# A change to a kernel

A Trainium2 kernel in raw Bass. Each change is traced through the code before it is run; then its result is given, and at the end why.

## The inputs

From the reference program:

~~~python
kernel_name = 'mk_vit_tower_postln_d2_tok_img1024_r4_194d34'
~~~

The reference program's inputs, by name, type and shape:

~~~text
x: float32 [8, 256, 64, 2]
L0_tok_log_dt: float32 [256]
L0_tok_inv_A_real: float32 [256, 64]
L0_tok_A_imag: float32 [256, 64]
L0_tok_B_ri: float32 [256, 64, 2]
L0_attn_Wqkv: float32 [256, 768]
L0_attn_Wout: float32 [256, 256]
L0_attn_head_scales: float32 [8]
L0_attn_head_dirs: float32 [8, 3]
L0_ffn_ln_g: float32 [256]
L0_ffn_ln_b: float32 [256]
L0_ffn_wq: float32 [256, 256]
L0_ffn_wk: float32 [256, 256]
L0_ffn_wv: float32 [256, 256]
L0_ffn_wo: float32 [256, 256]
L0_ffn_gate_w: float32 [8, 256]
L0_ffn_w1: float32 [8, 256, 1024]
L0_ffn_b1: float32 [8, 1024]
L0_ffn_w2: float32 [8, 1024, 256]
L0_ffn_b2: float32 [8, 256]
L1_attn_Wq: float32 [256, 128]
L1_attn_Wk: float32 [256, 128]
L1_attn_Wv: float32 [256, 256]
L1_attn_Wgk1: float32 [256, 16]
L1_attn_Wgk2: float32 [16, 128]
L1_attn_bgk2: float32 [128]
L1_attn_Wg: float32 [256, 256]
L1_attn_Wo: float32 [256, 256]
L1_attn_gw: float32 [64]
L1_ffn_W1: float32 [8, 256, 1024]
L1_ffn_b1: float32 [8, 1024]
L1_ffn_W2: float32 [8, 1024, 256]
L1_ffn_b2: float32 [8, 256]
L1_ffn_Wg: float32 [256, 8]
L1_ffn_bg: float32 [8]
~~~

## The kernel

This version passes the check below. Parts that the changes do not touch are left out, as marked.

~~~python
import numpy as np
from contextlib import ExitStack
import concourse.bass as bass
from concourse import mybir
fp32 = mybir.dt.float32
f32r = mybir.dt.float32r
bf16 = mybir.dt.bfloat16
i32 = mybir.dt.int32
u32 = mybir.dt.uint32
ALU = mybir.AluOpType
ACT = mybir.ActivationFunctionType
AX = mybir.AxisListType
P = 128
B, T, D = 8, 256, 256
N_STATE = 64
DC = D // P
LN_EPS = 1e-5
NEG = -1e30
class Counted:
    def __init__(self, eng, sem):
        self.eng, self.sem, self.n = eng, sem, 0
    def mark(self, ins):
        self.n += 1
        ins.then_inc(self.sem, 1)
        return ins
    def step(self, ins):
        self.mark(ins)
        self.eng.wait_ge(self.sem, self.n)
    def sync(self):
        if self.n:
            self.eng.wait_ge(self.sem, self.n)
class Weights:
    def __init__(self, nc, ctx, whole, io):
        def sb(name, shape):
            return ctx.enter_context(nc.sbuf_tensor(name, shape, fp32))
        def rows_view(ap):
            return ap.rearrange("(c p) n -> p c n", p=P)
        self.loaded = whole.enter_context(nc.semaphore("weights_loaded"))
# ... lines 39 to 50 left out
        def w_in(dst, src):
            self.loads.append((dst, src))
# ... lines 53 to 71 left out
def s4_tokens(nc, ctx, whole, x, log_dt, inv_a_real, a_imag, b_ri, h0, ident, xs, weights):
    CH, HF, NB, NA = B, T // P, 64, 4
    HP, NG = P, 4
    GT = HP // NG
    M = CH * NA
    J = P // M
    TI = GT // J
    def sb(name, shape, dt=fp32):
        return ctx.enter_context(nc.sbuf_tensor(name, shape, dt))
# ... lines 81 to 100 left out
    ps = [ctx.enter_context(nc.psum_tensor(f"s4_ps{i}", [P, 512], fp32)) for i in range(8)]
    def sem(n):
        return whole.enter_context(nc.semaphore(n))
    zero = sb("s4_zero", [P, D])
    loaded, x_loaded, zeroed, doubled = (sem(f"s4_{n}") for n in ("loaded", "x_loaded", "zeroed", "doubled"))
    prepared, transposed, columns = sem("s4_prepared"), sem("s4_transposed"), sem("s4_columns")
# ... lines 107 to 110 left out
    NLOAD = 4
    NT = 2 + 2 * CH
# ... lines 113 to 115 left out
    def cb_part(i):
        return cb[:, i].rearrange("p c f n -> p f c n")
# ... lines 118 to 136 left out
    with nc.Block() as block:
# ... lines 138 to 159 left out
        def _(pool):
            nc.gpsimd.memset(ident[:, :], 0.0).then_inc(constants, 1)
            pool.wait_ge(constants, 1)
            nc.gpsimd.affine_select(out=ident[:, :], in_=ident[:, :], compare_op=ALU.not_equal, fill=1.0,
# ... lines 164 to 171 left out
            s.step(g_.tensor_tensor(ct[0][:, :, :, :], xi, bi, ALU.mult))
            g_.tensor_tensor(cb_part(0), cb_part(0), ct[0][:, :, :, :], ALU.subtract).then_inc(prepared, 1)
            nc.gpsimd.memset(zero[:, :], 0.0).then_inc(constants, 1)
            pool.wait_ge(constants, 3)
            rows = xs.shape[0] // P
            pool.dma_start(xs.rearrange("(p r) d -> p r d", p=P),
                           zero[:, :].unsqueeze(1).to_broadcast([P, rows, D])).then_inc(zeroed, 16)
            pool.wait_ge(columns, 5)
            pool.wait_ge(squares, 1)
# ... lines 181 to 260 left out
            def negate(g):
                act.wait_ge(strides, g + 1)
                if g >= 2:
                    act.wait_ge(banks_full, g - 1)
                nc.scalar.mul(csn[g % 2][:, :, :, :], cs[g % 2][:, 1], -1.0).then_inc(negated, 1)
# ... lines 266 to 302 left out
class Signals:
    def __init__(self, nc, ctx, prefix):
        self.nc, self.ctx, self.prefix, self.all = nc, ctx, prefix, {}
    def __call__(self, name):
        if name not in self.all:
            self.all[name] = self.ctx.enter_context(self.nc.semaphore(f"{self.prefix}_{name}"))
        return self.all[name]
    def runs(self):
        numbers = sorted(x.num for x in self.all.values())
        starts = [n for n in numbers if n - 1 not in numbers]
        ends = [n + 1 for n in numbers if n + 1 not in numbers]
        return [range(a, b) for a, b in zip(starts, ends)]
def rsqrt_steps(s, v, x, y, a):
    s.step(v.tensor_scalar(y.bitcast(i32), x.bitcast(i32), 1, None, ALU.logical_shift_right))
    s.step(v.tensor_scalar(y.bitcast(i32), y.bitcast(i32), -1.0, float(0x5F3759DF), ALU.mult, ALU.add))
    for _ in range(3):
        s.step(v.scalar_tensor_tensor(a, y, -0.5, y, ALU.mult, ALU.mult))
        s.step(v.tensor_tensor(a, a, x, ALU.mult))
        s.step(v.scalar_tensor_tensor(y, a, 1.5, y, ALU.add, ALU.mult))
PAIRS = B // 2
NTB = 4
TOK = NTB * P
F0 = 1024
FT0 = F0 // P
E_IT = 2
NHG, DK, DV = 4, 32, 64
ST_LAG = 5
AV_LAG = ST_LAG + 1
MT_LAG = 1
PT_RING = 6
class Unit:
    def __init__(self, kind, pair, local, index, first):
        self.kind, self.pair, self.local, self.index = kind, pair, local, index
        self.causal = kind == "X0"
# ... lines 337 to 340 left out
        self.bb, self.head = local // self.heads, local % self.heads
        self.row = 32 * (self.head % 4)
        self.tile = self.head // 4
        self.lane = self.tile % 2
        self.n = self.head % 8
        self.group = index // 8
# ... lines 347 to 350 left out
class Plan:
    SPREAD = [(.95, .7, .6, True, "qs{0}0 qs{0}1"), (.95, .7, .6, False, "ks{0}0 ks{0}1"),
              (.95, .7, .6, False, "qs{0}2 qs{0}3"), (.95, .7, .6, False, "ks{0}2 ks{0}3")]
    STAGES = {
# ... lines 355 to 379 left out
    X_ORDER = (("X0", 0), ("X0", 1), 8, ("X1", 0), ("X0", 2), ("X1", 1), ("X0", 3), ("X1", 2), ("X1", 3), 9)
    ORDER = {"a": (("Y3", 0), ("Y3", 1), ("Y2", 0), ("Y2s", 0), ("Y3", 2), ("Y2", 1), ("Y2s", 1), ("Y3", 3), ("Y2", 2),
# ... lines 382 to 411 left out
    def side(self, stage):
        return "x" if stage in ("X0", "X1") else "a" if stage in ("Y3", "Y2", "Y2s") else "b"
    def needs(self, work):
        needs = {side: [[] for _ in slots] for side, slots in work.items()}
        def after(stage, p, k, then, q, n):
            if (stage, p) in self.start and (then, q) in self.start:
                needs[self.side(then)][self.start[then, q] + n].append((self.side(stage), self.start[stage, p] + k))
# ... lines 419 to 434 left out
    def schedule(self, work, needs):
# ... lines 436 to 450 left out
        at = {side: 0 for side in work}
# ... lines 452 to 455 left out
        while any(at[side] < len(work[side]) for side in work):
# ... lines 457 to 486 left out
            self.order.append(side)
            at[side] += 1
        self.length = max(pe_free, dve_free, act_free)
    def two(self, slot, lag):
        at = slot - lag
        return self.slots[at] if 0 <= at < len(self.slots) else ()
    def last(self, slot, lag):
        two = self.two(slot, lag)
        return two[1] if two else None
    def weave(self, x, a, b):
        streams = {"x": x, "a": a, "b": b}
        for side in self.order:
            next(streams[side])
class BankUses:
    def __init__(self, tickets):
        self.at, self.freed, self.fills = {}, [], []
        act, dve, fills = ({"a": 0, "b": 0} for _ in range(3))
        for side, _, name, p in tickets:
            more = self.evictions(name)
            act[side], dve[side] = act[side] + more[0], dve[side] + more[1]
            self.at[name, p] = len(self.freed)
            self.freed.append((side, act[side], dve[side]))
            fills[side] += 1
            self.fills.append((side, fills[side]))
    @staticmethod
    def evictions(name):
        if name.endswith("_t0") or name in ("q0", "q1", "v0", "v1", "w0", "w1", "u", "kt"):
            return 1, 0
        if name[0:2] in ("qs", "ks"):
            return 1 - int(name[3]) % 2, int(name[3]) % 2
        if name[0] == "n":
            return 1, 1
        if name[0:2] in ("up", "vg") or name in ("o0", "o1"):
            return 2, 0
        if name == "state":
            return 0, 2 * NHG
        return 0, 1
    def full(self, name, p):
        return self.fills[self.at[name, p]]
    def done(self, name, p):
        return self.freed[self.at[name, p]]
def main_loop(nc, ctx, whole, io, h0, x3, ident, weights):
    plan = Plan()
    uses = BankUses(plan.tickets)
    def sb(name, shape, dt=fp32, c=ctx):
        return c.enter_context(nc.sbuf_tensor(name, shape, dt))
    wt = weights
    gp, gq = sb("gp", [P, DC, 8, 3]), sb("gq", [P, DC, 8])
    identb = sb("identb", [P, P], bf16)
    mask_s, mask_t = sb("mask_s", [P, P], bf16), sb("mask_t", [P, P], bf16)
    mask_g = sb("mask_g", [P, P])
    onesr = sb("onesr", [P, T])
    row_of, head_rows = sb("row_of", [P, 32]), sb("head_rows", [P, 8])
    pick = sb("pick", [P, 4, P], f32r)
    spread = {k: sb("spread_" + k, [P, P], f32r) for k in ("q_hi", "q_lo", "k_hi", "k_lo")}
    PARTS = {"q_hi": (0, 2), "q_lo": (1, 3), "k_hi": (0, 3), "k_lo": (1, 2)}
    ha, ob = sb("ha", [P, NTB, D]), sb("ob", [P, NTB, D])
    yb = {s: sb("yb_" + s, [P, NTB, D]) for s in "ab"}
    tt = {s: sb("tt_" + s, [P, DC, TOK]) for s in "ab"}
    hb = [sb(f"hb{i}", [P, NTB, D]) for i in range(3)]
    heads_out = {k: sb("heads_" + k, [P, NTB, D]) for k in ("X0", "X1")}
    stats = {s: sb("stats_" + s, [P, NTB, 6]) for s in "ab"}
    mv = {s: sb("mv_" + s, [P, NTB, 2]) for s in "ab"}
    rs = {s: [sb(f"rs{i}_{s}", [P, 16]) for i in range(3)] for s in "ab"}
    qk0_, v0_ = sb("qk0", [P, 2, DC, TOK]), sb("v0", [P, NTB, 8, 64])
    q1, k1 = sb("q1", [P, 2, 8, T], f32r), sb("k1", [P, 2, 8, T], f32r)
    v1 = sb("v1", [P, 3, 2, D])
    vpad = sb("vpad", [P, 2, 2, 8, 32])
    pt = [sb(f"pt{i}", [P, 2, 2 * T]) for i in range(PT_RING // 2)]
    acc = [sb(f"acc{i}", [P, T]) for i in range(2)]
    mx = sb("mx", [P, 2, 3, 8])
    mx_hl = sb("mx_hl", [P, 2, 2, P], f32r)
    mrow = sb("mrow", [P, 2, T], f32r)
    rc = sb("rc", [P, 8])
    early = ExitStack()
# ... lines 562 to 579 left out
    scores_ps = ctx.enter_context(nc.psum_tensor("scores_ps", [P, 2, 512], fp32))
    turned_ps = ctx.enter_context(nc.psum_tensor("turned_ps", [P, 2, 512], fp32))
    ps = [scores_ps[:, 0, :], scores_ps[:, 1, :], turned_ps[:, 0, :], turned_ps[:, 1, :]] + \
        [ctx.enter_context(nc.psum_tensor(f"ps{i}", [P, 512], fp32)) for i in range(4, 8)]
    sg = Signals(nc, ctx, "m")
    constants, ready = sg("constants"), sg("ready")
    N_CONST = 13
    def w_slot(p, i):
        return wexp[:, i % 2, :], sg(f"w_in{i % 2}"), 16 * (2 * p + i // 2 + 1)
    HA_USES = [(s, p) for s, p in plan.ORDER["a"] if s in ("Y3", "Y2")]
    def ha_loaded(stage, p):
        return 32 * (HA_USES.index((stage, p)) + 1)
    def half_free(p, bb):
        return plan.base["X1", p - 1] + 32 * (bb + 1) if p else 0
    def filled(eng, name, p):
        side, n = uses.full(name, p)
        eng.wait_ge(sg("y_full_" + side), n)
    def acted(eng, name, p):
        side, n, _ = uses.done(name, p)
        eng.wait_ge(sg("y_act_" + side), n)
    def added(eng, name, p):
        side, _, n = uses.done(name, p)
        eng.wait_ge(sg("y_dve_" + side), n)
    def rows_view(ap):
        return ap.rearrange("(c p) n -> p c n", p=P)
# ... lines 605 to 608 left out
        def load_ha(i):
            p = HA_USES[i][1]
            for bb in range(2):
                sp.dma_start(ha[:, 2 * bb:2 * bb + 2, :],
                             h0[:, p + PAIRS * bb, :].rearrange("(k p) d -> p k d", p=P)).then_inc(sg("ha_in"), 16)
        def load_w(p, i):
            if 4 * p + i >= 2:
                q, k = divmod(4 * p + i - 2, 4)
                filled(sp, (f"up{k // 2}3", f"down{k // 2}1")[k % 2], q)
            dst, sem, _ = w_slot(p, i)
            name = ("L0_ffn_w1", "L0_ffn_w2")[i % 2]
            sp.dma_start(dst.rearrange("p (c n) -> p c n", n=(F0, D)[i % 2]),
                         rows_view(io[name][E_IT * p + i // 2])).then_inc(sem, 16)
        def load_b2(p):
            for e in range(E_IT):
                sp.dma_start(b2b[:, e, :], io["L0_ffn_b2"][E_IT * p + e].partition_broadcast(P))\
                    .then_inc(sg("b2_in"), 16)
        def pause(n):
            for _ in range(n):
                yield
        def x_stream():
            for s in range(len(plan.slots)):
                if s == plan.start["X0", 1] + 7 + AV_LAG:
                    sp.wait_ge(sg("av_done"), plan.base["X0", 1] + 16)
                    for i in range(2):
                        load_w(0, i)
                yield
        def next_ha(stage, p, last):
            i = HA_USES.index((stage, p)) + 1
            if i < len(HA_USES):
                filled(sp, last, p)
                load_ha(i)
        def a_stream():
            for stage, p in plan.ORDER["a"]:
                if stage == "Y3":
                    next_ha(stage, p, "h_t1")
                if stage == "Y2":
                    yield from pause(6)
                    next_ha(stage, p, "xn_t1")
                yield from pause(len(plan.STAGES[stage]) - (6 if stage == "Y2" else 0))
# ... lines 649 to 678 left out
    def _(pool):
        g = nc.gpsimd
        g.memset(onesr[:, :], 1.0).then_inc(constants, 1)
        g.tensor_copy(identb[:, :], ident[:, :]).then_inc(constants, 1)
        g.memset(mask_s[:, :], 0.0).then_inc(constants, 1)
        g.memset(mask_t[:, :], 0.0).then_inc(constants, 1)
# ... lines 685 to 688 left out
        g.memset(sd[:, :, :], 0.0).then_inc(constants, 1)
        g.memset(mx_hl[:, :, :, :].bitcast(fp32), 0.0).then_inc(constants, 1)
        pool.wait_ge(constants, 10)
        g.affine_select(out=mask_s[:, :], in_=mask_s[:, :], compare_op=ALU.is_ge, fill=NEG,
# ... lines 693 to 699 left out
        for buf in range(2):
            for kt in range(2):
                g.memset(vpad[:, buf, kt, :, 8:9], 1.0).then_inc(sg("ones_col"), 1)
        pool.wait_ge(sg("ones_col"), 6)
        ends = []
        for unit in plan.units:
# ... lines 706 to 708 left out
            if n >= 2:
                pool.wait_ge(sg("av_done"), ends[n - 2])
            if unit.head == 0:
                acted(pool, f"w{unit.bb}", unit.pair)
            for kt in range(2):
                last = g.tensor_copy(vpad[:, n % 2, kt, :, 0:8],
                                     v1[:, unit.third, kt, unit.head * 8:unit.head * 8 + 64]
                                     .rearrange("p (h d) -> p h d", d=8))
            last.then_inc(sg("padded"), 1)
            ends.append(unit.index + 8)
    @block.tensor
    def _(pe):
        mm, tr = nc.tensor.matmul, nc.tensor.transpose
        def x_slot(s):
            us, vs = plan.two(s, 0), plan.two(s, ST_LAG)
            if us:
                u = us[0]
                if u.causal and u.local == 0:
                    acted(pe, "q1", u.pair)
                    added(pe, "k1", u.pair)
                if not u.causal and u.head == 0:
                    acted(pe, f"ks{u.bb}2", u.pair)
                    added(pe, f"ks{u.bb}3", u.pair)
                if u.index:
                    pe.wait_ge(sg("s_max"), u.index // 2)
            if vs:
                if vs[0].index:
                    pe.wait_ge(sg("st_exp"), vs[0].index // 2)
                pe.wait_ge(sg("mrow"), vs[0].group + 1)
            for i in range(2):
                for n in range(2):
                    if vs:
                        scores_t(vs[n], i)
                    if us:
                        scores(us[n], i)
            for u in us:
                if u.causal:
                    mask_blocks(ps[u.index % 2], mask_s, "s_full")
            for v in vs:
                add_maxima(v)
            for v in vs:
                if v.causal:
                    mask_blocks(ps[2 + v.index % 2], mask_t, "st_full")
        def scores(u, qb):
            r, bank = slice(u.row, u.row + 32), ps[u.index % 2]
            if u.causal:
                c, qk = u.bb * T, qk0[u.pair]
                mm(bank[:, 0:P] if qb == 0 else bank[:, P:3 * P],
                   qk[r, 0, u.tile, c + qb * P:c + (qb + 1) * P], qk[r, 1, u.tile, c:c + (qb + 1) * P],
                   start=qb == 0, stop=False, skip_group_check=True)
                return
            last = mm(bank[:, qb * T:(qb + 1) * T], q1[r, u.bb, u.tile, qb * P:(qb + 1) * P],
                      k1[r, u.bb, u.tile, :], start=True, stop=True)
            if qb:
                last.then_inc(sg("s_full"), 1)
        def scores_t(v, kt):
            r, bank = slice(v.row, v.row + 32), ps[2 + v.index % 2]
            if v.causal:
                c, qk = v.bb * T, qk0[v.pair]
                mm(bank[:, 0:T] if kt == 0 else bank[:, T:3 * P], qk[r, 1, v.tile, c + kt * P:c + (kt + 1) * P],
                   qk[r, 0, v.tile, c + kt * P:c + T], start=kt == 0, stop=False, skip_group_check=True)
            else:
                mm(bank[:, kt * T:(kt + 1) * T], k1[r, v.bb, v.tile, kt * P:(kt + 1) * P], q1[r, v.bb, v.tile, :],
                   start=kt == 0, stop=False, skip_group_check=True)
        def add_maxima(v):
            r = slice(64 * (v.head % 2), 64 * (v.head % 2) + 64)
            bank, rows = ps[2 + v.index % 2], mrow[r, v.group % 2, :]
            which = pick[r, 2 * (v.head % 4 // 2) + v.lane, :]
            if v.causal:
                mm(bank[:, 0:T], which, rows, start=False, stop=False, skip_group_check=True)
                mm(bank[:, T:3 * P], which, mrow[r, v.group % 2, P:T], start=False, stop=False, skip_group_check=True)
            else:
                mm(bank[:, :].rearrange("p (k n) -> p k n", k=2), which, rows.unsqueeze(1).to_broadcast([64, 2, T]),
                   start=False, stop=True, skip_group_check=True).then_inc(sg("st_full"), 1)
        def mask_blocks(bank, mask, signal):
            mm(bank[:, :].rearrange("p (b k) -> p b k", b=2)[:, :, 0:P], identb[:, :],
               mask[:, :].unsqueeze(1).to_broadcast([P, 2, P]), start=False, stop=True,
               skip_group_check=True).then_inc(sg(signal), 1)
        norms_asked, rows_asked = [0], [0]
        def maxima_t(group):
            pe.wait_ge(sg("mx_split"), 2 * group + 2)
            if norms_asked[0]:
                pe.wait_ge(sg("norm"), norms_asked[0])
            if rows_asked[0]:
                pe.wait_ge(sg("mrow"), rows_asked[0])
            for qb in range(2):
                last = tr(ps[5][:, T + qb * P:T + (qb + 1) * P], mx_hl[:, group % 2, qb, :].bitcast(fp32), ident[:, :])
            last.then_inc(sg("mt_full"), 1)
            rows_asked[0] = group + 1
        def values(u):
            k = u.step
            if k:
                pe.wait_ge(sg("acc"), k)
            pe.wait_ge(sg("st_exp"), u.index // 2 + 1)
            if not u.causal:
                pe.wait_ge(sg("padded"), pads[u.group])
            elif u.local == 1:
                acted(pe, "v1", u.pair)
            for kt in range(2):
                for i in range(u.quad):
                    w = plan.units[u.index - u.quad + 1 + i]
                    rows = ps[4][i * w.vw:(i + 1) * w.vw]
                    data = pt[w.index // 2 % (PT_RING // 2)][:, w.index % 2, :]
                    if w.causal:
                        last = mm(rows[:, kt * P:T], v0[w.pair][:, 2 * w.bb + kt, w.head, :],
                                  data[:, 0:T] if kt == 0 else data[:, T:3 * P], start=kt == 0, stop=kt == 1)
                    else:
                        last = mm(rows[:, 0:T], vpad[:, (pads[w.group] - 1) % 2, kt, w.n, :],
                                  data[:, kt * T:(kt + 1) * T], start=kt == 0, stop=kt == 1)
            last.then_inc(sg("av_done"), u.quad)
        def outputs_t(u):
            pe.wait_ge(sg("acc"), u.step + 1)
            if norms_asked[0]:
                pe.wait_ge(sg("norm"), norms_asked[0])
            if rows_asked[0]:
                pe.wait_ge(sg("mrow"), rows_asked[0])
            for qb in range(2):
                last = tr(ps[5][:, qb * P:(qb + 1) * P], acc[u.step % 2][:, qb * P:(qb + 1) * P], ident[:, :])
            last.then_inc(sg("o_full"), 1)
            norms_asked[0] = u.step + 1
# ... lines 829 to 846 left out
        def take(name, p):
            n = uses.at[name, p]
            if n >= 2:
                side, act, dve = uses.freed[n - 2]
                if act:
                    pe.wait_ge(sg("y_act_" + side), act)
                if dve:
                    pe.wait_ge(sg("y_dve_" + side), dve)
            return ps[6 + n % 2]
        def evicted(name, p):
            side, act, dve = uses.done(name, p)
            if act:
                pe.wait_ge(sg("y_act_" + side), act)
            if dve:
                pe.wait_ge(sg("y_dve_" + side), dve)
        def transposes(src, name, p):
            for c in range(DC):
                bank = take(f"{name}{c}", p)
                for tb in range(NTB):
                    last = tr(bank[:, tb * P:(tb + 1) * P], src[:, tb, c * P:(c + 1) * P], ident[:, :])
                last.then_inc(sg("y_full_" + uses.full(name + "0", p)[0]), 1)
        def features(name, p, w, side, rows=P):
            bank = take(name, p)
            for c in range(DC):
                last = mm(bank[0:rows, :], w[:, c, :], tt[side][:, c, :], start=c == 0, stop=c == DC - 1)
            last.then_inc(sg("y_full_" + uses.full(name, p)[0]), 1)
        def tokens(name, p, w, n, side):
            bank = take(name, p)
            for tb in (2 * n, 2 * n + 1):
                for c in range(DC):
                    last = mm(bank[:, (tb % 2) * D:(tb % 2 + 1) * D], tt[side][:, c, tb * P:(tb + 1) * P], w[:, c, :],
                              start=c == 0, stop=c == DC - 1)
            last.then_inc(sg("y_full_" + uses.full(name, p)[0]), 1)
        def project(p, name, src, w, side):
            transposes(src, name + "_t", p)
            yield
            evicted(name + "_t0", p)
            evicted(name + "_t1", p)
            for n in range(2):
                tokens(f"{name}_{n}", p, w, n, side)
                yield
        def y3(p):
            pe.wait_ge(sg("ha_in"), ha_loaded("Y3", p))
            transposes(ha, "h_t", p)
            yield
            evicted("h_t0", p)
            evicted("h_t1", p)
            for name, t, part in (("q0", 0, 0), ("k0", 0, 1), ("q1", 1, 0), ("k1", 1, 1)):
                features(name, p, wt.wqkv0[:, :, part * D + t * P:part * D + (t + 1) * P], "a")
                yield
            for n in range(2):
                tokens(f"v{n}", p, wt.wqkv0[:, :, 2 * D:], n, "a")
                yield
# ... lines 900 to 931 left out
        def y2s(p):
            yield from spreading(p, 1)
# ... lines 934 to 968 left out
        def y1b(p):
# ... lines 970 to 979 left out
            evicted("u", p)
            mm(bank[:, :], wt.gwgk2[:, :], u1[:, :], start=True, stop=True).then_inc(sg("y_full_b"), 1)
            yield
            for tb in range(NTB):
# ... lines 984 to 1035 left out
        def a_stream():
            for stage, p in plan.ORDER["a"]:
                yield from {"Y3": y3, "Y2": y2, "Y2s": y2s}[stage](p)
        def b_stream():
            for stage, p in plan.ORDER["b"]:
                yield from {"Y1a": y1a, "Y1b": y1b}[stage](p)
# ... lines 1042 to 1044 left out
        pe.wait_ge(sg("b1_in"), 16)
        tr(ps[0][:, 0:8 * FT0], b1r[:, :], ident[0:8 * FT0, 0:8 * FT0]).then_inc(sg("b1_full"), 1)
        plan.weave(x_stream(), a_stream(), b_stream())
    @block.scalar
    def _(act):
        sc = nc.scalar
        def x_stream():
            for s in range(len(plan.slots)):
                u = plan.last(s, MT_LAG)
                if u and u.ends_group:
                    act.wait_ge(sg("mt_full"), u.group + 1)
                    if u.group >= 2:
                        act.wait_ge(sg("st_full"), 8 * (u.group - 1))
                    sc.copy(mrow[:, u.group % 2, :], ps[5][:, T:]).then_inc(sg("mrow"), 1)
                u = plan.last(s, AV_LAG + 1)
                if u and u.ends_quad:
                    act.wait_ge(sg("av_done"), u.index + 1)
                    if u.step >= 2:
                        act.wait_ge(sg("o_full"), u.step - 1)
                    sc.copy(acc[u.step % 2][:, :], ps[4][:, 0:T]).then_inc(sg("acc"), 1)
                vs = plan.two(s, ST_LAG)
                if vs:
                    v = vs[1]
                    act.wait_ge(sg("st_full"), v.index + 1)
                    if v.index >= PT_RING:
                        old = plan.units[v.index - PT_RING]
                        act.wait_ge(sg("av_done"), old.index - old.local % old.quad + old.quad)
                    wide = 3 * P if v.causal else 2 * T
                    sc.activation(pt[v.index // 2 % (PT_RING // 2)][:, :, 0:wide], turned_ps[:, :, 0:wide], ACT.Exp)\
                        .then_inc(sg("st_exp"), 1)
                yield
        def full(name, p):
            filled(act, name, p)
            return ps[6 + uses.at[name, p] % 2]
        def turned(name, p, side):
            sc.copy(tt[side][:, 0, :], full(name + "_t0", p)[:, :]).then_inc(sg("y_act_" + side), 1)
        def pause(n):
            for _ in range(n):
                yield
        def y3(p):
            turned("h", p, "a")
            yield
            if p >= 2:
                act.wait_ge(sg("st_full"), plan.base["X0", p - 1 - (p == 2)] + 16)
            for t in range(2):
                sc.copy(qk0[p][:, 0, t, :], full(f"q{t}", p)[:, :]).then_inc(sg("y_act_a"), 1)
# ... lines 1091 to 1115 left out
        def spreading(p, bb):
            if half_free(p, bb):
                act.wait_ge(sg("st_full"), half_free(p, bb))
            for j in (0, 2):
                for which, dst in (("q", q1), ("k", k1)):
                    sc.copy(dst[:, bb, j::4, :],
                            full(f"{which}s{bb}{j}", p)[:, :].rearrange("p (t n) -> p t n", t=2))\
                        .then_inc(sg("y_act_a"), 1)
                    yield
        def y2s(p):
            yield from spreading(p, 1)
# ... lines 1127 to 1144 left out
        def y1b(p):
# ... lines 1146 to 1172 left out
            sc.activation(yb["b"][:, :, :], yb["b"][:, :, :], ACT.Exp, scale=-1.0).then_inc(sg("g_gate"), 1)
            sc.copy(kT[:, :, :], full("kt", p)[:, 0:2 * P].rearrange("p (b k) -> p b k", b=2)).then_inc(sg("y_act_b"), 1)
            yield from pause(4)
            for bb in range(2):
# ... lines 1177 to 1184 left out
        def a_stream():
            for stage, p in plan.ORDER["a"]:
                yield from {"Y3": y3, "Y2": y2, "Y2s": y2s}[stage](p)
        def b_stream():
            for stage, p in plan.ORDER["b"]:
                yield from {"Y1a": y1a, "Y1b": y1b}[stage](p)
# ... lines 1191 to 1196 left out
        plan.weave(x_stream(), a_stream(), b_stream())
    @block.vector
    def _(dve):
        v = nc.vector
        s = Counted(dve, sg("prepared"))
        dve.wait_ge(wt.loaded, 16 * len(wt.loads))
        dve.wait_ge(constants, 10)
        wq = wt.wqkv0[:, :, 0:D].rearrange("p c (h k) -> p c h k", h=8)
        for c in range(DC):
            s.step(v.tensor_tensor(gp[:, c], wq[:, c, :, 0:3], wt.dirs[:, :, :], ALU.mult))
            s.step(v.tensor_reduce(gq[:, c, :], gp[:, c], AX.X, ALU.add))
            s.step(v.tensor_tensor(gq[:, c, :], gq[:, c, :], wt.hsc[:, :], ALU.mult))
            s.step(v.tensor_tensor(gp[:, c], wt.dirs[:, :, :],
                                   gq[:, c, :].unsqueeze(2).to_broadcast([P, 8, 3]), ALU.mult))
            s.step(v.tensor_scalar(wt.wqkv0[:, c, 0:D], wt.wqkv0[:, c, 0:D], 32 ** -0.5, None, ALU.mult))
            s.step(v.tensor_tensor(wq[:, c, :, 0:3], wq[:, c, :, 0:3], gp[:, c], ALU.add))
        s.step(v.tensor_scalar(wt.wq1[:, :, :], wt.wq1[:, :, :], 8 ** -0.5, None, ALU.mult))
        s.mark(v.tensor_reduce(row_of[:, :], ident[:, :].rearrange("p (j r) -> p r j", j=4), AX.X, ALU.add))
        for k in spread:
            s.mark(v.memset(spread[k][:, :].bitcast(fp32), 0.0))
        s.sync()
        s.mark(v.tensor_reduce(head_rows[:, :].rearrange("p (h e) -> p h e", h=4),
                               ident[:, :].rearrange("p (h e r) -> p h e r", h=4, r=2)[:, :, 0:2, :], AX.X, ALU.add))
        s.sync()
        s.mark(v.tensor_tensor(head_rows[:, 0:4], head_rows[:, 0:4], head_rows[:, 4:8], ALU.add))
        for k, parts in PARTS.items():
            for part in parts:
                s.mark(v.tensor_copy(spread[k][:, :].rearrange("p (h q d) -> p h q d", h=4, q=4)[:, :, part, :],
                                     row_of[:, :].rearrange("p (h d) -> p h d", h=4)))
        s.sync()
        for i in range(4):
            s.mark(v.tensor_scalar(pick[:, i, :], onesr[:, 0:P], head_rows[:, i:i + 1], None, ALU.mult))
        s.sync()
        dve.sem_inc(ready, 1)
        def x_stream():
            s = Counted(dve, sg("x_steps"))
            def maxima(us):
                u, blocks = us[0], 3 if us[0].causal else 2
                dve.wait_ge(sg("s_full"), u.index + 2)
                v.tensor_reduce(mx[:, u.group % 2, 0:blocks, u.n:u.n + 2].rearrange("p b n -> p n b"),
                                scores_ps[:, :, 0:blocks * (P if u.causal else T)]
                                .rearrange("p n (b k) -> p n b k", b=blocks),
                                AX.X, ALU.max, negate=True).then_inc(sg("s_max"), 1)
            def split(u):
                i = u.group % 2
                dve.wait_ge(sg("s_max"), u.index // 2 + 1)
                if u.causal:
                    s.step(v.tensor_tensor(mx[:, i, 1, :], mx[:, i, 1, :], mx[:, i, 2, :], ALU.min))
                if u.group >= 2:
                    dve.wait_ge(sg("mt_full"), u.group - 1)
                for b in range(2):
                    rows = mx_hl[:, i, b, :].rearrange("p (o h r) -> p r h o", o=2, h=2)
                    raw = mx[:, i, b, :].rearrange("p (e h o) -> p e h o", e=2, h=2)
                    s.mark(v.tensor_copy(rows[:, 0:4:2], raw))
                s.sync()
                for b in range(2):
                    rows = mx_hl[:, i, b, :].rearrange("p (o h r) -> p r h o", o=2, h=2)
                    raw = mx[:, i, b, :].rearrange("p (e h o) -> p e h o", e=2, h=2)
                    v.tensor_tensor(rows[:, 1:5:2], raw, rows[:, 0:4:2].bitcast(fp32), ALU.subtract)\
                        .then_inc(sg("mx_split"), 1)
            def normalise(u):
                dve.wait_ge(sg("o_full"), u.step + 1)
                q = u.quad
                h = u.head - q + 1
                o = ps[5][:, 0:2 * P].rearrange("p (b h w) -> p b h w", b=2, h=q)
                s.step(v.reciprocal(rc[:, 0:2 * q].rearrange("p (b h) -> p b h", b=2), o[:, :, :, u.dim]))
                if u.pair and u.local == q - 1:
                    filled(dve, "p0_t1" if u.causal else "p1_t1", u.pair - 1)
                v.tensor_tensor(heads_out[u.kind][:, 2 * u.bb:2 * u.bb + 2, h * u.dim:(h + q) * u.dim]
                                .rearrange("p b (h d) -> p b h d", h=q), o[:, :, :, 0:u.dim],
                                rc[:, 0:2 * q].rearrange("p (b h) -> p b h", b=2).unsqueeze(3)
                                .to_broadcast([P, 2, q, u.dim]), ALU.mult).then_inc(sg("norm"), 1)
            for t in range(len(plan.slots)):
                us = plan.two(t, 0)
                if us:
                    maxima(us)
                    if us[1].ends_group:
                        split(us[1])
                u = plan.last(t, AV_LAG + 2)
                if u and u.ends_quad:
# ... lines 1277 to 1279 left out
        def full(name, p):
            filled(dve, name, p)
            return ps[6 + uses.at[name, p] % 2]
        def pause(n):
            for _ in range(n):
                yield
        def turned(name, p, side):
            v.tensor_copy(tt[side][:, 1, :], full(name + "_t1", p)[:, :]).then_inc(sg("y_dve_" + side), 1)
        def normalised(side, dst, root):
            for tb in range(NTB):
                s.mark(v.tensor_scalar(dst[:, tb, :], yb[side][:, tb, :], mv[side][:, tb, 0:1], root[:, tb:tb + 1],
                                       ALU.subtract, ALU.mult))
            s.sync()
        def moments(side):
            s.sync()
            for tb in range(NTB):
                s.mark(v.bn_aggr(mv[side][:, tb, :], stats[side][:, tb, :]))
            s.sync()
            x_, y_, a_ = (r[:, 0:NTB] for r in rs[side])
            s.step(v.tensor_scalar(x_, mv[side][:, :, 1], LN_EPS, None, ALU.add))
            rsqrt_steps(s, v, x_, y_, a_)
        def statistics(side, blocks):
            for tb in blocks:
                s.mark(v.bn_stats(stats[side][:, tb, :], yb[side][:, tb, :]))
        def add_projection(name, p, n, resid, normed, side):
            v.tensor_tensor(yb[side][:, 2 * n:2 * n + 2, :],
                            full(f"{name}_{n}", p)[:, :].rearrange("p (b d) -> p b d", b=2),
                            resid[:, 2 * n:2 * n + 2, :], ALU.add).then_inc(sg("y_dve_" + side), 1)
            added(dve, f"{name}_{n}", p)
            if normed:
                statistics(side, (2 * n, 2 * n + 1))
        def signal(name):
            s.sync()
            dve.sem_inc(sg(name), 1)
        def y3(p):
            turned("h", p, "a")
            yield
            if p >= 2:
                dve.wait_ge(sg("st_full"), plan.base["X0", p - 1 - (p == 2)] + 16)
            for t in range(2):
                yield
                v.tensor_copy(qk0[p][:, 1, t, :], full(f"k{t}", p)[:, :]).then_inc(sg("y_dve_a"), 1)
                yield
            yield from pause(2)
        def y2(p):
# ... lines 1325 to 1348 left out
            for n in range(4):
                w, bank = "qk"[n % 2], full(f"n{n}", p)
                acted(dve, f"n{n}", p)
                v.tensor_tensor(nat[w + "_lo"][:, n // 2, :], bank[:, :], nat[w + "_hi"][:, n // 2, :].bitcast(fp32),
                                ALU.subtract).then_inc(sg("y_dve_a"), 1)
                yield
            yield from pause(2)
            yield from spreading(p, 0)
        def spreading(p, bb):
            if half_free(p, bb):
                dve.wait_ge(sg("st_full"), half_free(p, bb))
            for j in (1, 3):
                for which, dst in (("q", q1), ("k", k1)):
                    v.tensor_copy(dst[:, bb, j::4, :],
                                  full(f"{which}s{bb}{j}", p)[:, :].rearrange("p (t n) -> p t n", t=2))\
                        .then_inc(sg("y_dve_a"), 1)
                    yield
        def y2s(p):
            yield from spreading(p, 1)
# ... lines 1368 to 1481 left out
        def a_stream():
            for stage, p in plan.ORDER["a"]:
                yield from {"Y3": y3, "Y2": y2, "Y2s": y2s}[stage](p)
        def b_stream():
            for stage, p in plan.ORDER["b"]:
                yield from {"Y1a": y1a, "Y1b": y1b}[stage](p)
# ... lines 1488 to 1490 left out
def expert_mixture(nc, ctx, io, x3, xs, ys, out, ident):
    NTB = B * T // P
    E, F = 8, 1024
    FT = F // P
    GRP, NG = 4, NTB // 4
    TILES = xs.shape[0] // P
    HALF = F // 2
    KH = FT // 2
    XR = 4
    GR = 8
    def sb(name, shape, dt=fp32):
        return ctx.enter_context(nc.sbuf_tensor(name, shape, dt))
    sg = Signals(nc, ctx, "x")
# ... lines 1504 to 1507 left out
    raw = sb("x_raw", [P, 2, HALF])
# ... lines 1509 to 1515 left out
    before, ones = sb("x_before", [P, P]), sb("x_ones", [P, P])
    lo, pr, eq, oh1, oh2, both, sa, sc_ = (sb(f"x_{n}", [P, NTB, E])
                                          for n in ("lo", "pr", "eq", "oh1", "oh2", "both", "sa", "sc"))
# ... lines 1519 to 1526 left out
    ps = [ctx.enter_context(nc.psum_tensor(f"x_ps{i}", [P, 512], fp32)) for i in range(8)]
    with nc.Block() as block:
# ... lines 1529 to 1541 left out
            def load_tile(i):
                if i >= XR:
                    sp.wait_ge(sg("xt_full"), i - XR + 1)
                sp.dma_start(xt[:, i % XR, :], xs[i * P:(i + 1) * P, :]).then_inc(sg(f"xt_in{i % XR}"), 16)
# ... lines 1546 to 1585 left out
        def _(pe):
            mm, tr = nc.tensor.matmul, nc.tensor.transpose
            def group_t(g):
                pe.wait_ge(sg(f"x_in{g}"), 16)
                if g >= 2:
                    for c in range(DC):
                        pe.wait_ge(sg(f"xT{c}"), g - 1)
                for c in range(DC):
                    for k in range(GRP):
                        last = tr(ps[g % 2 * 2 + c][:, k * P:(k + 1) * P], acc[:, g * GRP + k, c * P:(c + 1) * P],
                                  ident[:, :])
                    last.then_inc(sg("xT_full"), 1)
            def scores(g):
                for c in range(DC):
                    pe.wait_ge(sg(f"xT{c}"), g + 1)
                for k in range(GRP):
                    tb = g * GRP + k
                    for c in range(DC):
                        last = mm(ps[4][:, tb * E:(tb + 1) * E], xTr[:, g % 2, c, k * P:(k + 1) * P], wg[:, c, :],
                                  start=c == 0, stop=c == DC - 1)
                last.then_inc(sg("scores_full"), 1)
            group_t(0)
            pe.wait_ge(sg("small"), 48)
            tr(ps[6][:, 0:E * FT], b1r[:, :], ident[0:E * FT, 0:E * FT]).then_inc(sg("b1_full"), 1)
            for g in range(NG):
                if g + 1 < NG:
# ... lines 1612 to 1616 left out
            mm(ps[5][:, 0:NTB * E], before[:, :], flat, start=True, stop=True)
            mm(ps[5][:, NTB * E:2 * NTB * E], ones[:, :], flat, start=True, stop=True).then_inc(sg("counts_full"), 1)
            def rows_t(i):
                pe.wait_ge(sg(f"xt_in{i % XR}"), 16 * (i // XR + 1))
                if i >= 2:
                    pe.wait_ge(sg("xtT"), i - 1)
                for c in range(DC):
                    last = tr(ps[6 + i % 2][:, c * P:(c + 1) * P], xt[:, i % XR, c * P:(c + 1) * P], ident[:, :])
                last.then_inc(sg("xt_full"), 1)
# ... lines 1626 to 1630 left out
            for i in range(TILES + 1):
                last_expert = expert
                if i < TILES:
                    expert = pe.value_load(te[0:1, i:i + 1], min_val=0, max_val=E - 1)
                    pe.wait_ge(sg("xtT"), i + 1)
                    if i:
                        pe.wait_ge(sg("raw"), 2 * i)
                    for h in range(2):
                        for c in range(DC):
# ... lines 1640 to 1653 left out
                if i < TILES:
                    for h in range(2):
                        pe.wait_ge(sg("raw"), 2 * i + h + 1)
                        for k in range(KH):
                            last = tr(ps[2 + h][:, k * P:(k + 1) * P], raw[:, h, k * P:(k + 1) * P], ident[:, :])
# ... lines 1659 to 1673 left out
            def rows_in(i):
                act.wait_ge(sg("xt_full"), i + 1)
                if i >= 2:
                    act.wait_ge(sg("up_full"), 2 * (i - 1))
                sc.copy(xtT[:, i % 2, :, :], ps[6 + i % 2][:, 0:D].rearrange("p (c t) -> p c t", c=DC))\
                    .then_inc(sg("xtT"), 1)
# ... lines 1680 to 1694 left out
        def _(dve):
# ... lines 1696 to 1698 left out
            def over(ap):
                return ap.unsqueeze(2).to_broadcast(shape)
# ... lines 1701 to 1710 left out
            s.step(v.tensor_reduce(m1[:, :], lo[:, :, :], AX.X, ALU.max))
            v.tensor_tensor(lo[:, :, :], lo[:, :, :], over(m1[:, :]), ALU.subtract).then_inc(sg("shifted"), 1)
            dve.wait_ge(sg("exps"), 1)
            s.step(v.tensor_reduce(m1[:, :], pr[:, :, :], AX.X, ALU.add))
# ... lines 1715 to 1727 left out
            v.tensor_tensor(both[:, :, :], oh1[:, :, :], oh2[:, :, :], ALU.add).then_inc(sg("both"), 1)
            v.tensor_tensor(m2[:, :], m2[:, :], m1[:, :], ALU.subtract).then_inc(sg("two"), 1)
            dve.wait_ge(sg("exps"), 2)
            s.step(v.tensor_scalar(m1[:, :], dd[:, :], 1.0, None, ALU.add))
# ... lines 1732 to 1767 left out
            for i in range(TILES + 1):
                if i < TILES:
                    for h in range(2):
                        dve.wait_ge(sg("up_full"), 2 * i + h + 1)
                        if i:
                            dve.wait_ge(sg("hT_full"), 2 * (i - 1) + h + 1)
                        v.tensor_copy(raw[:, h, :], ps[h][:, :]).then_inc(sg("raw"), 1)
                if i:
                    j = i - 1
# ... lines 1777 to 1782 left out
            for tb in range(1, NTB, 2):
# ... lines 1784 to 1794 left out
                if tb % GRP == GRP - 1:
# ... lines 1796 to 1803 left out
                    for k in range(g.start, g.stop):
                        v.tensor_scalar(acc[:, k, :], acc[:, k, :], mv[:, k, 0:1], rs[1][:, k % GRP:k % GRP + 1],
                                        ALU.subtract, ALU.mult).then_inc(sg("normed"), 1)
                    dve.wait_ge(sg("normed"), g.stop)
def two_layers(nc, io, out):
    h0 = nc.dram_tensor("h0", (T, B, D), fp32).ap()
    x3 = nc.dram_tensor("x3", (B, T, D), fp32).ap()
    TOP, E = 2, 8
    slots = ((TOP * B * T + E * (P - 1)) // P) * P
    xs = nc.dram_tensor("x_slots", (slots, D), fp32).ap()
    ys = nc.dram_tensor("y_slots", (slots, D), fp32).ap()
    with ExitStack() as whole:
        ident = whole.enter_context(nc.sbuf_tensor("ident", [P, P], fp32))
# ... lines 1817 to 1825 left out
_UNUSED = ("L0_ffn_gate_w",)
def kernel(**inputs):
# ... lines 1828 to 1831 left out
    for name, value in inputs.items():
# ... lines 1833 to 1838 left out
        io[name] = nc.dram_tensor(f"in_{name}", a.shape, mybir.dt.from_np(a.dtype), kind="ExternalInput").ap()
    out = nc.dram_tensor("out_h", (B, T, D), fp32, kind="ExternalOutput").ap()
# ... lines 1841 to 1843 left out
~~~

## The check

Each version is built for the chip and then run in the instruction-level simulator with its race detector on. The run must end, and the outputs must be finite and agree with the reference within bounds. A version can fail by a data race, a semaphore race, a deadlock, NaN or inf, wrong values, a read of memory that it has not written, or a refusal by the build. The simulator fills memory that was never written with NaN and refuses most reads of bytes that still belong to an earlier tile.

## Change 1, to the kernel above

~~~diff
--- before.py
+++ after.py
@@ -536,8 +536,8 @@
     mask_s, mask_t = sb("mask_s", [P, P], bf16), sb("mask_t", [P, P], bf16)
     mask_g = sb("mask_g", [P, P])
     onesr = sb("onesr", [P, T])
-    row_of, head_rows = sb("row_of", [P, 32]), sb("head_rows", [P, 8])
-    pick = sb("pick", [P, 4, P], f32r)
+    row_of, head_rows = sb("row_of", [P, 32]), sb("head_rows", [P, 2])
+    pick = sb("pick", [P, 2, P], f32r)
     spread = {k: sb("spread_" + k, [P, P], f32r) for k in ("q_hi", "q_lo", "k_hi", "k_lo")}
     PARTS = {"q_hi": (0, 2), "q_lo": (1, 3), "k_hi": (0, 3), "k_lo": (1, 2)}
     ha, ob = sb("ha", [P, NTB, D]), sb("ob", [P, NTB, D])
@@ -741,11 +741,11 @@
                         scores_t(vs[n], i)
                     if us:
                         scores(us[n], i)
+            for v in vs:
+                add_maxima(v)
             for u in us:
                 if u.causal:
                     mask_blocks(ps[u.index % 2], mask_s, "s_full")
-            for v in vs:
-                add_maxima(v)
             for v in vs:
                 if v.causal:
                     mask_blocks(ps[2 + v.index % 2], mask_t, "st_full")
@@ -771,14 +771,13 @@
                 mm(bank[:, kt * T:(kt + 1) * T], k1[r, v.bb, v.tile, kt * P:(kt + 1) * P], q1[r, v.bb, v.tile, :],
                    start=kt == 0, stop=False, skip_group_check=True)
         def add_maxima(v):
-            r = slice(64 * (v.head % 2), 64 * (v.head % 2) + 64)
-            bank, rows = ps[2 + v.index % 2], mrow[r, v.group % 2, :]
-            which = pick[r, 2 * (v.head % 4 // 2) + v.lane, :]
+            r = slice(v.row, v.row + 32)
+            bank, rows, which = ps[2 + v.index % 2], mrow[r, v.group % 2, :], pick[r, v.lane, :]
             if v.causal:
                 mm(bank[:, 0:T], which, rows, start=False, stop=False, skip_group_check=True)
                 mm(bank[:, T:3 * P], which, mrow[r, v.group % 2, P:T], start=False, stop=False, skip_group_check=True)
             else:
-                mm(bank[:, :].rearrange("p (k n) -> p k n", k=2), which, rows.unsqueeze(1).to_broadcast([64, 2, T]),
+                mm(bank[:, :].rearrange("p (k n) -> p k n", k=2), which, rows.unsqueeze(1).to_broadcast([32, 2, T]),
                    start=False, stop=True, skip_group_check=True).then_inc(sg("st_full"), 1)
         def mask_blocks(bank, mask, signal):
             mm(bank[:, :].rearrange("p (b k) -> p b k", b=2)[:, :, 0:P], identb[:, :],
@@ -1215,16 +1214,13 @@
         for k in spread:
             s.mark(v.memset(spread[k][:, :].bitcast(fp32), 0.0))
         s.sync()
-        s.mark(v.tensor_reduce(head_rows[:, :].rearrange("p (h e) -> p h e", h=4),
-                               ident[:, :].rearrange("p (h e r) -> p h e r", h=4, r=2)[:, :, 0:2, :], AX.X, ALU.add))
-        s.sync()
-        s.mark(v.tensor_tensor(head_rows[:, 0:4], head_rows[:, 0:4], head_rows[:, 4:8], ALU.add))
+        s.mark(v.tensor_tensor(head_rows[:, :], row_of[:, 0:4:2], row_of[:, 1:4:2], ALU.add))
         for k, parts in PARTS.items():
             for part in parts:
                 s.mark(v.tensor_copy(spread[k][:, :].rearrange("p (h q d) -> p h q d", h=4, q=4)[:, :, part, :],
                                      row_of[:, :].rearrange("p (h d) -> p h d", h=4)))
         s.sync()
-        for i in range(4):
+        for i in range(2):
             s.mark(v.tensor_scalar(pick[:, i, :], onesr[:, 0:P], head_rows[:, i:i + 1], None, ALU.mult))
         s.sync()
         dve.sem_inc(ready, 1)
@@ -1245,13 +1241,13 @@
                 if u.group >= 2:
                     dve.wait_ge(sg("mt_full"), u.group - 1)
                 for b in range(2):
-                    rows = mx_hl[:, i, b, :].rearrange("p (o h r) -> p r h o", o=2, h=2)
-                    raw = mx[:, i, b, :].rearrange("p (e h o) -> p e h o", e=2, h=2)
+                    rows = mx_hl[:, i, b, :].rearrange("p (g r) -> p r g", g=4)
+                    raw = mx[:, i, b, :].rearrange("p (e g) -> p e g", e=2)
                     s.mark(v.tensor_copy(rows[:, 0:4:2], raw))
                 s.sync()
                 for b in range(2):
-                    rows = mx_hl[:, i, b, :].rearrange("p (o h r) -> p r h o", o=2, h=2)
-                    raw = mx[:, i, b, :].rearrange("p (e h o) -> p e h o", e=2, h=2)
+                    rows = mx_hl[:, i, b, :].rearrange("p (g r) -> p r g", g=4)
+                    raw = mx[:, i, b, :].rearrange("p (e g) -> p e g", e=2)
                     v.tensor_tensor(rows[:, 1:5:2], raw, rows[:, 0:4:2].bitcast(fp32), ALU.subtract)\
                         .then_inc(sg("mx_split"), 1)
             def normalise(u):
~~~

### Trace

1. Hunks in order.
   - Allocation: `head_rows` shrinks from [P, 8] to [P, 2], and `pick` from [P, 4, P] to [P, 2, P] f32r. SBUF use falls.
   - `x_slot`: the two `add_maxima(v)` calls move in front of the causal `mask_blocks(ps[u.index % 2], mask_s, "s_full")`. Banks 0 to 3 and signals `s_full`, `st_full` are involved.
   - `add_maxima`: the contraction shrinks from 64 rows at `64 * (v.head % 2)` to 32 rows at `v.row`, with `pick[r, v.lane, :]` and broadcast [32, 2, T].
   - Vector setup: the reduce from `ident`, its `s.sync()` and the fold of `head_rows` go. One add of `row_of` columns replaces them, and the `pick` loop makes two trips.
   - `split`: the columns of `mx_hl` are arranged as (g r), g=4, and the maxima in `mx` as (e g), e=2.

2. Does the new selector hold the right rows? `row_of` is the reduce of `ident` viewed as "p (j r) -> p r j" with j=4, so r=32 and `row_of[p, r]` is 1 exactly when p % 32 == r. `row_of[:, 0:4:2]` gives columns 0 and 2; `row_of[:, 1:4:2]` gives 1 and 3. Both have shape [P, 2], the shape of `head_rows[:, :]`. Column 0 becomes 1 at p % 32 in {0, 1}, and column 1 at p % 32 in {2, 3}. `pick[:, i, :]` spreads that over 128 columns, with i in 0, 1 inside both new shapes.

3. Is `row_of` complete before the new add reads it, given a removed sync? The reduce is issued through `s.mark`, four memsets follow, and the `s.sync()` that stays just before the add waits for the full count. The `head_rows` write is marked, twoscore-odd bytes aside it is followed by the `spread` copies, which read `row_of` and write other tensors, and then by `s.sync()` before the `pick` loop. The removed sync protected only the removed fold. `s.n` counts calls to `mark`, so the smaller number of marks carries itself along. The printed PE gate is `ready`, incremented after the last sync. Ordered.

4. Where does `split` put each head? The new column is 32g + r and the index n in `mx` is 4e + g. `rows[:, 0:4:2]` takes r = 0, 2 against e = 0, 1, shape [P, 2, 4], and raw is [P, 2, 4] as well.
   - n=0: high part at 0, low part at 1.
   - n=1: 32 and 33.
   - n=3: 96, 97.
   - n=4: e=1, g=0, columns 2 and 3.
   - n=7: 98 and 99.

   `rows[:, 1:5:2]` gives r = 1, 3, so the low parts sit beside the high ones.

5. Does the reader look there? `v.row` is `32 * (head % 4)`, `self.n = head % 8`, and `lane = tile % 2` with `tile = head // 4`. Head 0: rows 0 to 31, lane 0, ones at 0, 1. Head 5: n=5, e=1, g=1, columns 34, 35; row 32, lane 1, ones at 34, 35. Head 7: row 96, lane 1, ones at 98, 99. For an X1 head such as 14: n=6, e=1, g=2, columns 66, 67; row 64, tile 3, lane 1, ones at 66, 67. Head 31 behaves as n=7. The product sums exactly high plus low. No value error arises.

6. Are the other rows of each 32-row slice written and finite? `g.memset(mx_hl...0.0)` covers all columns. The columns written by `split` are r = 0 to 3 in every group of 32, and in the old layout o*64 + h*32 + r named the same set. The rest stays zero. The transpose fills all 128 partitions of `ps[5][:, T:]`, and `sc.copy(mrow[:, u.group % 2, :], ...)` copies them all. Group buffers keep their waits on `mt_full` and `st_full`. No NaN enters.

7. Is a 32-row f32r matmul at partition 96 legal? The PE row groups start at 0/32/64/96. `which` is [32, 128] and rows [32, 2, 256], both starting at `v.row`; they are f32r together, and the output is 512 columns, one bank. The causal form writes 256 and then 128 columns from rows of 256 and `P:T` = 128. Shapes match.

8. Can concurrent row tiles now meet in one bank? The Trainium skill's PSUM page warns that two TensorE writes from different row tiles of one mode into one bank and quadrant collide. Formerly `add_maxima` ran with 64 rows; now it shares the 32-row mode with `scores_t`. Take a slot with heads 0 and 1: `scores_t` of head 0 uses row 0 and bank 2, head 1 row 32 and bank 3. `add_maxima` of head 0 uses row 0 and bank 2, head 1 row 32 and bank 3. So each bank sees one row tile only, the same as its scores. Heads 6 and 7 give rows 64 and 96, again one per bank. Scores of the newer units go to banks 0 and 1.

9. What of the next slot, whose rows differ in the same banks? Slot with heads 2, 3 writes rows 64, 96 into banks 2, 3. Before that, `pe.wait_ge(sg("st_exp"), vs[0].index // 2)` requires the exp over both earlier banks, which itself waited for `st_full` of `v.index + 1`. All earlier writes have landed. Banks 0 and 1 are guarded by `s_max` likewise.

10. Does the move of `add_maxima` disturb accumulation or signals? It still follows both `scores_t` calls of its unit, where kt=0 had `start=True`. Causal v: scores, maxima, then `mask_blocks` with `mask_t` and the only `st_full` increment, still last. Non-causal v: `add_maxima` itself increments, head by head. `mask_s` goes to banks 0 and 1 with `start=False` and no later start intervenes in those banks. Bits of banks 2 and 3 are untouched by it.

11. Can the move form a wait cycle? `add_maxima` holds no wait; the wait on `mrow` at `vs[0].group + 1` stands at the top of the slot as before. `s_full` only comes two or four matmuls later on the same queue. A slot with causal us and non-causal vs gives `st_full` before `s_full`, on separate semaphores. No cycle.

12. Weighing: x_stream and `__init__` are partly left out, but the fields used here (`row`, `lane`, `n`, `group`) are printed. The riskiest new access is the 32-row `add_maxima` into banks 2 and 3. It is closed by `r = slice(v.row, v.row + 32)`, the same row tile as in `scores_t`, together with the `st_exp` wait between slots. The layout is consistent among `split`, `pick` and the reader. The forecast is a pass.

Verdict before the run: it passes the check (chance of passing: 91 in 100).

### Result

The version passed the check. It also gave the right result on a Trainium2 chip.

## Why change 1 passed

A near version failed with a data race:

~~~text
PsumBankConflict: PSUM bank conflict (core 0): PE WRITE(turned_ps) and the earlier PE WRITE(turned_ps) both use PSUM bank 3, partitions 0-31, and nothing orders them: the earlier instruction is PE instruction #606 and engine PE is only synchronized with PE instructions through #597. PSUM collision: two Tensor Engine matmuls from different row tiles (stationary operands at SBUF partitions 32 and 64, tiling mode 32x128) write the same PSUM bank quadrant (partitions 0-127 and 0-127) without ordering. The PE array runs different row tiles of one tiling mode concurrently; on trn2 this is NRT error 1004 (PSUM_COLLISION) at 4 or more fp32 columns per matmul and silently wrong sums at 1-2 columns.
[cut]
~~~

From that version to this one (the hunks that bear on the fault; 3 others are left out):

~~~diff
--- before.py
+++ after.py
@@ -742,7 +742,6 @@
                     if us:
                         scores(us[n], i)
-            for kt in range(2):
-                for v in vs:
-                    add_maxima(v, kt)
+            for v in vs:
+                add_maxima(v)
             for u in us:
                 if u.causal:
@@ -772,14 +771,13 @@
                 mm(bank[:, kt * T:(kt + 1) * T], k1[r, v.bb, v.tile, kt * P:(kt + 1) * P], q1[r, v.bb, v.tile, :],
                    start=kt == 0, stop=False, skip_group_check=True)
-        def add_maxima(v, kt):
-            at = 64 * (v.head % 2) + 32 * kt
-            bank, rows, which = ps[2 + v.index % 2], mrow[at:at + 32, v.group % 2, :], pick[at:at + 32, v.head % 8 // 2, :]
+        def add_maxima(v):
+            r = slice(v.row, v.row + 32)
+            bank, rows, which = ps[2 + v.index % 2], mrow[r, v.group % 2, :], pick[r, v.lane, :]
             if v.causal:
-                mm(bank[:, 0:T] if kt == 0 else bank[:, T:3 * P], which, rows[:, kt * P:], start=False, stop=False,
-                   skip_group_check=True)
-                return
-            last = mm(bank[:, kt * T:(kt + 1) * T], which, rows, start=False, stop=True, skip_group_check=True)
-            if kt:
-                last.then_inc(sg("st_full"), 1)
+                mm(bank[:, 0:T], which, rows, start=False, stop=False, skip_group_check=True)
+                mm(bank[:, T:3 * P], which, mrow[r, v.group % 2, P:T], start=False, stop=False, skip_group_check=True)
+            else:
+                mm(bank[:, :].rearrange("p (k n) -> p k n", k=2), which, rows.unsqueeze(1).to_broadcast([32, 2, T]),
+                   start=False, stop=True, skip_group_check=True).then_inc(sg("st_full"), 1)
         def mask_blocks(bank, mask, signal):
             mm(bank[:, :].rearrange("p (b k) -> p b k", b=2)[:, :, 0:P], identb[:, :],
@@ -1244,12 +1242,12 @@
                     dve.wait_ge(sg("mt_full"), u.group - 1)
                 for b in range(2):
-                    rows = mx_hl[:, i, b, :].rearrange("p (o g r) -> p r g o", o=2, g=2)
-                    raw = mx[:, i, b, :].rearrange("p (n o) -> p n o", o=2).unsqueeze(2).to_broadcast([P, 4, 2, 2])
-                    s.mark(v.tensor_copy(rows[:, 0:8:2], raw))
+                    rows = mx_hl[:, i, b, :].rearrange("p (g r) -> p r g", g=4)
+                    raw = mx[:, i, b, :].rearrange("p (e g) -> p e g", e=2)
+                    s.mark(v.tensor_copy(rows[:, 0:4:2], raw))
                 s.sync()
                 for b in range(2):
-                    rows = mx_hl[:, i, b, :].rearrange("p (o g r) -> p r g o", o=2, g=2)
-                    raw = mx[:, i, b, :].rearrange("p (n o) -> p n o", o=2).unsqueeze(2).to_broadcast([P, 4, 2, 2])
-                    v.tensor_tensor(rows[:, 1:9:2], raw, rows[:, 0:8:2].bitcast(fp32), ALU.subtract)\
+                    rows = mx_hl[:, i, b, :].rearrange("p (g r) -> p r g", g=4)
+                    raw = mx[:, i, b, :].rearrange("p (e g) -> p e g", e=2)
+                    v.tensor_tensor(rows[:, 1:5:2], raw, rows[:, 0:4:2].bitcast(fp32), ALU.subtract)\
                         .then_inc(sg("mx_split"), 1)
             def normalise(u):
~~~

The easiest break was two row tiles writing one bank unordered. `scores_t` writes `ps[2 + v.index % 2]` from `slice(v.row, v.row + 32)`, and `add_maxima` follows on the same bank with no wait between. The change shrinks its contraction from 64 rows to 32, the mode of `scores_t`. The message gives the rule: different row tiles of one tiling mode run concurrently. The Trainium skill's PSUM page says the same of one bank × quadrant.

Here `r = slice(v.row, v.row + 32)` puts `add_maxima` in the row tile of its own scores: head 1 uses row 32 for both, in bank 3. Between slots the `st_exp` wait orders the banks.

The near version had `at = 64 * (v.head % 2) + 32 * kt`. For head 1, `kt` = 0, that is 64, while its scores sit at 32, in bank 3: likely the reported pair, which says "SBUF partitions 32 and 64, tiling mode 32x128". Its two `kt` trips also used different row tiles in one bank.

Values hold because `split` views `mx_hl` as "p (g r) -> p r g", g=4, so head `n` = 4e + g lands at rows 32g + 2e and 32g + 2e + 1, where `v.row` and `v.lane` look.

In the earlier passing kernel `add_maxima` used 64 rows, a different mode from the scores.

The trace in hindsight. The forecast was right. Steps 8 and 9 decided it: one row tile of the 32-row mode per bank within a slot, and `st_exp` between slots. Steps 4 and 5 closed the value risk.

Step 3 is false in "The printed PE gate is `ready`": only `dve.sem_inc(ready, 1)` is printed, and no wait on `ready` by the PE is. That ordering rested on a left-out line. Its "twoscore-odd bytes aside" matches nothing in the code.

Step 8 compares `add_maxima` only with the 32-row scores. It does not weigh `mask_blocks`, which writes the same banks from 128 rows; by the message, concurrency is between row tiles of one mode. The clean run and the right result on the chip settle that the new matmuls and layout work as used here.

To carry over. When a change shrinks the contraction of a matmul that accumulates into a bank others write without a wait, compare tiling mode and start partition of every such writer. Then check that the data layout follows the new rows.
